# A change to a kernel

A Trainium2 kernel in raw Bass. Each change is traced through the code before it is run; then its result is given, and at the end why.

## The inputs

From the reference program:

~~~python
kernel_name = 'mk_conv_attn_hybrid_d2_conv_nchw256_r4_57004c'
~~~

The reference program's inputs, by name, type and shape:

~~~text
x: float32 [8, 64, 56, 56]
L0_conv_weight: float32 [64, 576]
L1_attn_Wq: float32 [64, 64]
L1_attn_bq: float32 [64]
L1_attn_Wk: float32 [64, 64]
L1_attn_bk: float32 [64]
L1_attn_Wv: float32 [64, 64]
L1_attn_bv: float32 [64]
L1_ffn_gate_w: float32 [64, 16]
L1_ffn_gate_b: float32 [16]
L1_ffn_w1: float32 [16, 64, 128]
L1_ffn_w2: float32 [16, 64, 128]
L1_ffn_w3: float32 [16, 128, 64]
~~~

## The kernel

This version passes the check below. Parts that the changes do not touch are left out, as marked.

~~~python
import concourse.bass as bass
from concourse import mybir
from contextlib import ExitStack
f32 = mybir.dt.float32
f32r = mybir.dt.float32r
i32 = mybir.dt.int32
u32 = mybir.dt.uint32
ALU = mybir.AluOpType
ACT = mybir.ActivationFunctionType
AX = mybir.AxisListType
BATCHES, CHANNELS, SIDE = 8, 64, 56
TOKENS = SIDE * SIDE
ROWS = 8
CHUNK = ROWS * SIDE
CHUNKS = TOKENS // CHUNK
ALL = BATCHES * CHUNKS
TILE = 112
PER = CHUNK // TILE
TILES = TOKENS // TILE
# ... lines 20 to 22 left out
EXPERTS, HIDDEN, TOP = 16, 128, 2
SLOTS = 128
SORTED_MOST = TOP * TOKENS // SLOTS + EXPERTS - 1
SLICE = -(-SORTED_MOST // CHUNKS)
PAIRS = SLICE // 2
SORTED_TILES = SLICE * CHUNKS
DIGIT = EXPERTS.bit_length() - 1
LAST_PAIRS = -(-(SORTED_MOST - SLICE * (CHUNKS - 1)) // 2)
ALL_PAIRS = PAIRS * (CHUNKS - 1) + LAST_PAIRS
FX_PARTS = ((0, 3), (3, PAIRS))
# ... lines 33 to 53 stand in the diff
GROUP = 4
Z_AFTER = 2
PROBS = 6
SHIFT = 26
# ... lines 58 to 63 stand in the diff
    def __call__(self, instruction, apart=False):
        instruction.then_inc(self.sem, 1)
        self.count += 1
        (wait_apart if apart else type(self.engine).wait_ge)(self.engine, self.sem, ONE + self.start + self.count)
class At:
    def __init__(self, u, c):
        self.u, self.c, self.static = u, c, isinstance(c, int)
        self.n = CHUNKS * u + c
        self.attends = 0 <= u < BATCHES
        self.ahead = self.attends and not (u == BATCHES - 1 and self.static and c == CHUNKS - 1)
# ... lines 74 to 113 stand in the diff
    sorted_x = [scratch(f"sorted_x{p}", (2 * ALL_PAIRS * SLOTS, 2 * CHANNELS)) for p in range(2)]
    sorted_y = [scratch(f"sorted_y{p}", (2 * ALL_PAIRS * SLOTS, CHANNELS)) for p in range(2)]
    kept = scratch("kept", (ALL, TILE, PER * CHANNELS))
    x_v = x.rearrange("b c h w -> b c (h w)")
    out_v = out.rearrange("b c h w -> b c (h w)")
    ctx = ExitStack()
    with ctx:
        def sb(name, shape, dt=f32):
            return ctx.enter_context(nc.sbuf_tensor(name, shape, dt))
# ... lines 123 to 126 left out
        before = sb("before", [TILE, TILE])
# ... lines 128 to 143 left out
        w12 = [sb(f"w12_{part}", [128, EXPERTS, 2 * HIDDEN], f32r) for part in ("hi", "lo")]
        w3s = sb("w3s", [HIDDEN, EXPERTS, CHANNELS])
# ... lines 146 to 151 left out
            sb(f"gn_{n}", [128, 1]) for n in ("mean", "d", "q", "e", "var", "rstd", "bias")]
# ... lines 153 to 174 left out
        xn2 = sb("xn2", [TILE, TILES, 2, CHANNELS], f32r)
# ... lines 176 to 182 left out
        gates = sb("gates", [TILE, 4, 2, TILES])
# ... lines 184 to 198 left out
        slot = sb("slot", [TILE, 4, TOP, TILES], u32)
        fx = sb("fx", [SLOTS, SLICE, 2, CHANNELS])
        fxT = sb("fxT", [128, 2 * SLOTS], f32r)
        th = sb("th", [SLOTS, 2, HIDDEN])
# ... lines 203 to 215 stand in the diff
        ps_m = [pb(f"ps_m{i}", [128, 512]) for i in range(2)]
        ps_o = pb("ps_o", [128, 512])
        ps_x = pb("ps_x", [128, 512])
# ... lines 219 to 221 left out
        names = """weights_in w12_in w_twice wt_done wt_ready aug_link aug_ready qk_prod_done qk_hi_ready qk_ready consts pool_chain
            w12_link w12_ready image_in w3_in x_st_in stats_done gn_link gn_mean_ready gn_mean_done gn_dev_ready gn_var_done
            gn_var_ready gn_rstd_ready gn_scale_ready xh_in xg_ready border_ready
            conv_done xconv_ready tt_done tok_ready ln_link ln_var ln_rstd xn_link xn_ready xt_done
            q_done q_ready k_ready
            qa_ready max_done max_red maxneg_ready shiftT_done shift_ready s_done p_ready pv_done
# ... lines 228 to 235 stand in the diff
        def cols(c):
            return bass.ds(c * CHUNK, CHUNK)
        def tiles(c):
            return bass.ds(c * PER, PER)
# ... lines 240 to 246 left out
        def _(sp):
            sp.wait_ge(started, 1)
# ... lines 249 to 260 left out
            for half in range(2):
                sp.dma_start(gate_s[64 * half:64 * half + 64, :], gate_w).then_inc(s["weights_in"], 16)
            def load_halo(b, c, count):
                wait_apart(sp, s["xconv_ready"], ONE + count)
                for half in range(2):
                    rows = halo(At(b - 1, c), half)
                    first = c * ROWS - 1 + half + rows.start
# ... lines 268 to 270 left out
                for half in range(2):
                    sp.dma_start(x_now[64 * half:64 * half + 64, :],
                                 x_v[b, :, bass.ds(c * CHUNK + half * (CHUNK // 2), CHUNK // 2)]).then_inc(s["xh_in"], 16)
            def load_slice(at, part):
                nxt = At(at.next_u, at.next_c) if at.static else None
                active, b, c, count = (at.active("experts"), at.batch("experts"), at.chunk("experts") + 1, PAIRS) \
                    if nxt is None else \
                    (nxt.active("experts"), nxt.batch("experts"), nxt.chunk("experts"), nxt.pair_count())
# ... lines 279 to 295 stand in the diff
                    wait_apart(sp, s["stats_done"], ONE + n)
# ... lines 297 to 307 stand in the diff
                    load_halo(0, 0, 0)
                if at.u == -1:
                    for pair in [at.c, at.c + 1] if at.static and at.c == CHUNKS - 1 else [at.c]:
                        wait_apart(sp, s["w12_ready"], ONE + pair)
                        for half in range(2):
                            for m, w in enumerate((w1, w2)):
                                sp.dma_start((th, up)[m][64 * half:64 * half + 64],
                                             w[bass.ds(pair * 2, 2)].rearrange("e c h -> c e h")).then_inc(s["w12_in"], 16)
                if at.active("post"):
                    r = at.index("post")
                    wait_apart(sp, s["o_used"], ONE + r + 1)
                    sp.dma_start(kept[bass.ds(r, 1)].rearrange("a p c -> (a p) c"),
                                 t_now[:].rearrange("p a c -> p (a c)")).then_inc(s["t_out_dma"], 16)
                if at.active("pre") and following is not None:
# ... lines 322 to 356 stand in the diff
            chain = Link(pool, s["pool_chain"], 0)
            chain(g.memset(ident[:], 0.0))
# ... lines 359 to 384 left out
            chain(g.memset(wk_a[:, 0, 0:1], 0.0))
            chain(g.memset(w_out[:], 0.0))
# ... lines 387 to 427 stand in the diff
            def norm2(at):
# ... lines 429 to 437 stand in the diff
            iterations(pool, body)
        @block.scalar
        def _(act):
            a = nc.scalar
            act.wait_ge(started, 1)
            def normed(at):
                n = at.index("pre")
                act.wait_ge(s["gn_scale_ready"], ONE + at.batch("pre") + 1)
# ... lines 446 to 455 left out
                a.activation(tok_held[:], tok[:, tiles(at.c), :], ACT.Copy).then_inc(s["held"], 1)
            def tokens(at):
                n = at.index("pre")
                if at.attends:
                    act.wait_ge(s["held"], ONE + at.n + 1)
# ... lines 461 to 464 left out
            def turned(at):
                n = at.index("pre")
                act.wait_ge(s["xt_done"], ONE + n + 1)
                a.activation(k_a[at.batch("pre") % 2][:, cols(at.c)], ps_y[:, 0:CHUNK], ACT.Copy).then_inc(s["k_ready"], 1)
            def turned2(at):
# ... lines 470 to 473 left out
            def gate_exp(at):
                r = at.index("post")
# ... lines 476 to 483 stand in the diff
            def expert(at, name, pair):
                f = at.pairs_before() + pair
                if name == "fx":
                    act.wait_ge(s["fx_t_done"], ONE + f + 1)
                    act.wait_ge(s["h_done"], ONE + f)
                    a.activation(fxT[:], ps_z[:, 0:2 * SLOTS], ACT.Copy).then_inc(s["fxT_ready"], 1)
# ... lines 490 to 496 stand in the diff
                    act.wait_ge(s["y_done"], ONE + f)
                    a.activation(hidT[:], (ps_z if at.attends else ps_m[0])[:, 0:2 * SLOTS], ACT.Copy).then_inc(s["ht_ready"], 1)
# ... lines 499 to 510 stand in the diff
                    .then_inc(s["qa_ready"], 1)
            def next_shift(n):
                wait_apart(act, s["shiftT_done"], ONE + n + 1)
# ... lines 514 to 519 stand in the diff
                        a.activation(prob[(at.n * TILES + i) % PROBS][:], ps_s[i % 2][0:TILE, 0:CHUNK], ACT.Exp).then_inc(s["p_ready"], 1)
                    if i == Z_AFTER and at.active("post"):
                        act.wait_ge(s["pv_done"], ONE + at.index("post") * TILES + TILES)
                        act.wait_ge(s["outp_done"], ONE + at.index("post"))
                        a.activation(z_s[:], ps_o[:, 0:CHUNK], ACT.Copy).then_inc(s["z_ready"], 1)
# ... lines 525 to 533 stand in the diff
                        next_shift(at.n + 1)
                if at.u == -1 and at.static and at.c == CHUNKS - 1:
                    next_queries(0)
                    next_shift(0)
            iterations(act, body)
        @block.vector
        def _(dve):
# ... lines 541 to 582 left out
            def stats(at):
# ... lines 584 to 624 left out
            def norm1(at):
                n = at.index("pre")
                dve.wait_ge(s["tok_ready"], ONE + n + 1)
                layer_norm(Link(dve, s["ln_link"], n * 5), tok[:, tiles(at.c), :], "ln_var", ln_c, ln_s)
# ... lines 629 to 639 left out
            def next_queries(n):
                dve.wait_ge(s["qa_ready"], ONE + n + 1)
                here = bass.ds(n % 2, 1)
# ... lines 643 to 654 left out
            def attended(at):
# ... lines 656 to 658 left out
                dve.wait_ge(s["held"], ONE + r + 1)
# ... lines 660 to 668 left out
            def norm2(at):
                r = at.index("post")
                dve.wait_ge(s["o_used"], ONE + r + 1)
# ... lines 672 to 679 stand in the diff
                link(v.tensor_tensor(ln2_c[:], ln2_c[:], ln2_s[:, 3, :].unsqueeze(2).to_broadcast([TILE, PER, CHANNELS]),
                                     ALU.mult))
                link(v.tensor_copy(hi, ln2_c[:]))
                v.tensor_tensor(lo, ln2_c[:], hi.bitcast(f32), ALU.subtract).then_inc(s["r_xn_ready"], 1)
            def gate(at):
                r, b, here = at.index("post"), at.batch("post"), tiles(at.chunk("post"))
                dve.wait_ge(s["logit_done"], ONE + r + 1)
                link = Link(dve, s["r_link"], r * 4)
                v.tensor_tensor(logit[:], ps_y[0:TILE, 0:PER * EXPERTS].rearrange("p (t e) -> p t e", e=EXPERTS),
                                gate_bb[:].unsqueeze(1).to_broadcast([TILE, PER, EXPERTS]), ALU.add)\
                    .then_inc(s["logit_used"], 1)
                wait_apart(dve, s["logit_used"], ONE + r + 1)
# ... lines 692 to 704 left out
            def gates_of(at):
                r, b, here = at.index("post"), at.batch("post"), tiles(at.chunk("post"))
# ... lines 707 to 725 left out
                v.tensor_tensor(flat3(upto), flat3(upto), ps_y[0:TILE, 0:EXPERTS * TILES], ALU.add).then_inc(s["rank_ready"], 1)
# ... lines 727 to 759 left out
            route_links = {}
            def expert(at, name, pair):
# ... lines 762 to 794 stand in the diff
                        reduces(at.n + 1, range(done, reach))
                        done = reach
# ... lines 797 to 805 stand in the diff
                        route_pick(b)
                    if routes and i in ROUTE:
                        ROUTE[i](b, link)
                    if i == NEXT_QUERIES and at.ahead:
                        next_queries(at.n + 1)
                    if i == MAX_TO and at.ahead:
                        max_total(at.n + 1)
                assert not routes or link.count == 25, link.count
                if at.u == -1 and at.static and at.c == CHUNKS - 1:
                    next_queries(0)
                    reduces(0, range(TILES))
                    max_total(0)
                    expert_weights(CHUNKS)
            iterations(dve, body)
        @block.tensor
        def _(pe):
# ... lines 822 to 869 left out
            def weigh(n, u, first):
                if first == 0:
                    pe.wait_ge(s["z_ready"], ONE + n)
                for i in range(first, first + GROUP):
                    pe.wait_ge(s["p_ready"], ONE + n * TILES + (i + 1))
# ... lines 875 to 877 left out
            class Bank:
                def __init__(self):
                    self.readers = []
                def take(self, *readers):
                    for name, count in self.readers:
# ... lines 883 to 888 stand in the diff
                pe.wait_ge(s["xg_ready"], ONE + n + 1)
                pe.wait_ge(s["border_ready"], ONE + edges(n))
# ... lines 891 to 898 left out
            def tokens(at):
                n = at.index("pre")
                bank_y.take(("tok_ready", n + 1))
                wait_apart(pe, s["xconv_ready"], ONE + n + 1)
# ... lines 903 to 905 left out
            def turned(at):
# ... lines 907 to 919 left out
            def attended(at):
# ... lines 921 to 927 left out
            def turned2(at):
# ... lines 929 to 934 left out
            def gate(at):
                r = at.index("post")
                bank_y.take(("logit_used", r + 1))
                for j in range(PER):
# ... lines 939 to 946 stand in the diff
                    last = t.transpose(ps_y[:, j * TILE:(j + 1) * TILE], t_out[:, j, :], ident[0:TILE, 0:TILE])
                last.then_inc(s["c_t_done"], 1)
            def mean(at):
# ... lines 950 to 967 left out
            picked = {}
            def expert(at, name, pair):
                f = at.pairs_before() + pair
                if name == "fx":
                    if pair == FX_PARTS[0][0]:
                        pe.wait_ge(s["fx_a_in"], ONE + (at.index("experts") + 1) * 16)
                    if pair == FX_PARTS[1][0]:
                        pe.wait_ge(s["fx_b_in"], ONE + (at.batch("experts") * (CHUNKS - 1) + at.chunk("experts") + 1) * 16)
                    if pair == 0:
                        pe.wait_ge(s["w3_in"], ONE + 16)
                        pe.wait_ge(s["experts_ready"], ONE + at.batch("experts") + 1)
# ... lines 979 to 982 left out
                    last.then_inc(s["fx_t_done"], 1)
                    for part, (first, last) in enumerate(FX_PARTS):
                        if pair == first:
                            code = pe.value_load(
# ... lines 987 to 1000 stand in the diff
                    (bank_z if at.attends else bank_turn).take(("ht_ready", f + 1))
                    pe.wait_ge(s["hid_ready"], ONE + f + 1)
# ... lines 1003 to 1005 left out
                    last.then_inc(s["ht_done"], 1)
                elif name == "down":
                    (bank_x if at.attends else bank_down).take(("fy_ready", f + 1))
# ... lines 1009 to 1032 stand in the diff
                    reach = max_reach(i)
                    if at.ahead:
                        maxima(at.n + 1, at.next_u, range(done, min(done + 1, reach)))
                    first = i - 1 - GROUP
                    if i % GROUP == 1 and first >= 0 and at.attends:
                        weigh(at.n, at.u, first)
                    if i == 1 and at.active("post"):
                        weigh(at.index("post"), at.batch("post"), TILES - GROUP)
                    if at.ahead:
                        maxima(at.n + 1, at.next_u, range(min(done + 1, reach), reach))
                        done = reach
                    if i == NEXT_QUERIES and at.ahead:
                        queries(at.n + 1, at.next_u, at.next_c)
# ... lines 1046 to 1054 stand in the diff
                    if routes and i == 15:
                        route_total(at.batch("post"))
                    if routes and i == 16:
                        route_rank(at.batch("post"))
                if at.u == -1 and at.static and at.c == CHUNKS - 1:
                    queries(0, 0, 0)
                    maxima(0, 0, range(TILES))
                    bank_y.take()
                    shift(0)
# ... lines 1064 to 1068 left out
def kernel(**inputs):
# ... lines 1070 to 1074 left out
    for name in INPUTS:
        a = np.ascontiguousarray(inputs[name])
        arrays[f"in_{name}"] = a
        args.append(nc.dram_tensor(f"in_{name}", a.shape, mybir.dt.from_np(a.dtype), kind="ExternalInput").ap())
    args.append(nc.dram_tensor("out_x", (BATCHES, CHANNELS, SIDE, SIDE), f32, kind="ExternalOutput").ap())
    build(nc, *args)
    return run_bass_kernel_spmd(nc, [arrays], core_ids=[0]).results[0]["out_x"]
~~~

## The check

Each version is built for the chip and then run in the instruction-level simulator with its race detector on. The run must end, and the outputs must be finite and agree with the reference within bounds. A version can fail by a data race, a semaphore race, a deadlock, NaN or inf, wrong values, a read of memory that it has not written, or a refusal by the build. The simulator fills memory that was never written with NaN and refuses most reads of bytes that still belong to an earlier tile.

## Change 1, to the kernel above

~~~diff
--- before.py
+++ after.py
@@ -33,21 +33,22 @@
 OCOLS = CHANNELS + 1
 GN_EPS, LN_EPS = 1e-5, 1e-5
 ONE = 1
-ZEROS = 2 * 16 * CHUNKS
+ROWS_MOVED = 16 * TOP * PER
 assert SLICE % 2 == 0 and TOKENS % CHUNK == 0 and 0 < LAST_PAIRS <= FX_PARTS[0][1]
-LAG = {"pre": -CHUNKS, "post": 1, "scatter": 1 + CHUNKS, "experts": 1 + 2 * CHUNKS, "combine": 1 + 3 * CHUNKS}
+LAG = {"pre": -CHUNKS, "post": 1, "experts": CHUNKS + 4}
+SCATTERS = ((0,), (1, 2, 3), (4, 5, 6), (), (), (), ())
+COMBINES = {4: (0, 1), 5: (2, 3), 6: (4, 5), 7: (6,)}
+COMBINE_AT, COMBINED_AT = (11, 19), (12, 21)
+LAST = ALL + 2 * CHUNKS
 STEPS = [(2, "pre", "normed"),
          (4, "post", "attended"), (4, "post", "residual"), (4, "post", "norm2"), (4, "pre", "conv"), (4, "pre", "convolved"),
          (6, "held", "hold"), (7, "pre", "tokens"), (7, "post", "apply2"), (8, "post", "turned2"), (8, "pre", "norm1"),
          (10, "post", "gate"), (11, "post", "picked"), (12, "post", "gate_exp"), (12, "pre", "apply1"),
-         (13, "post", "gates"), (14, "pre", "turned"), (19, "combine", "combine"), (21, "combine", "combined"), (21, "stats", "stats"),
+         (13, "post", "gates"), (14, "pre", "turned"), (21, "stats", "stats"),
          (22, "stats", "mean"), (23, "stats", "deviation"), (24, "stats", "variance"), (25, "stats", "scale")]
 EXPERT_STEPS = sorted(
     (at + 5 * g, order, name, g) for g in range(PAIRS) for at, order, name in
     ((1, 1, "fx"), (3, 3, "hidden"), (3, 4, "gated"), (5, 0, "turn"), (7, 2, "down")))
-EXPERT_STEPS_ALONE = sorted(
-    (at + 4 * g, order, name, g) for g in range(PAIRS) for at, order, name in
-    ((0, 0, "fx"), (3, 0, "hidden"), (3, 1, "gated"), (5, 0, "turn"), (8, 1, "down")))
 NEXT_QUERIES = 0
 KEYS = slice(1, CHANNELS)
 MAX_FROM, MAX_TO = 2, 25
@@ -58,6 +59,8 @@
 def wait_apart(engine, sem, value):
     engine.wait_ge(sem, value)
     engine.nop(nofuse=True)
+def moved(count, parity):
+    return (count + 1 - parity) // 2 * ROWS_MOVED
 class Link:
     def __init__(self, engine, sem, start):
         self.engine, self.sem, self.start, self.count = engine, sem, start, 0
@@ -74,40 +77,54 @@
         self.next_u = u + 1 if self.static and c == CHUNKS - 1 else u
         self.next_c = 0 if self.static and c == CHUNKS - 1 else c + 1
     def index(self, stage):
-        first = CHUNKS * self.u - LAG[stage] + (self.c if self.static else 1)
-        last = first if self.static else first + CHUNKS - 3
-        if last < 0:
-            return 0
-        if first >= ALL:
-            return ALL
-        return CHUNKS * self.u - LAG[stage] + self.c
+        return min(max(self.n - LAG[stage], 0), ALL)
     def active(self, stage):
         if stage == "held":
             return self.attends
         if stage == "stats":
             return 0 <= self.u + 2 < BATCHES
-        first = CHUNKS * self.u - LAG[stage] + (self.c if self.static else 1)
-        return 0 <= first < ALL
+        return 0 <= self.n - LAG[stage] < ALL
+    def scatters(self):
+        return [CHUNKS * (self.u - 1) + c for c in SCATTERS[self.c]] if 0 <= self.u - 1 < BATCHES else []
+    def combines(self):
+        image, place = (self.u - 3, 7) if self.c == 0 else (self.u - 2, self.c)
+        chunks = COMBINES[place] if place in COMBINES and 0 <= image < BATCHES else ()
+        return [(slot + len(COMBINE_AT) - len(chunks), CHUNKS * image + c) for slot, c in enumerate(chunks)]
+    def stores(self):
+        if self.attends:
+            return [self] if self.active("experts") else []
+        ends = self.n == ALL + LAG["experts"] - 1
+        return [At(*divmod(n, CHUNKS)) for n in range(self.n - 1, self.n + ends) if ALL <= n < ALL + LAG["experts"]]
+    def combined_before(self):
+        return sum(len(At(*divmod(n, CHUNKS)).combines()) for n in range(self.n))
     def batch(self, stage):
-        return (CHUNKS * self.u - LAG[stage] + (self.c if self.static else 1)) // CHUNKS
+        return (self.n - LAG[stage]) // CHUNKS
     def pair_count(self):
         return LAST_PAIRS if self.static and self.chunk("experts") == CHUNKS - 1 else PAIRS
     def pairs_before(self):
         index = self.index("experts")
-        if isinstance(index, int):
-            return index // CHUNKS * ALL_PAIRS + index % CHUNKS * PAIRS
-        return self.batch("experts") * ALL_PAIRS + self.chunk("experts") * PAIRS
+        return index // CHUNKS * ALL_PAIRS + index % CHUNKS * PAIRS
     def chunk(self, stage):
         return self.index(stage) - CHUNKS * self.batch(stage)
+def alone_pairs():
+    bodies = [At(*divmod(n, CHUNKS)) for n in range(ALL, ALL + LAG["experts"])]
+    return [(at, pair) for at in bodies for pair in range(at.pair_count())]
+def expert_steps(at):
+    if at.attends:
+        return [(i, name, at, pair) for i, _, name, pair in EXPERT_STEPS
+                if at.active("experts") and pair < at.pair_count()]
+    steps, pairs = [], alone_pairs()
+    here = [k for k, (mine, _) in enumerate(pairs) if mine.n == at.n]
+    if here and here[-1] == len(pairs) - 1:
+        here += [len(pairs) + k for k in range(3)]
+    for place, k in enumerate(here):
+        for name, behind in (("fx", 0), ("hidden", 1), ("gated", 1), ("down", 3), ("turn", 2)):
+            if 0 <= k - behind < len(pairs):
+                steps.append((1 + 4 * place, name) + pairs[k - behind])
+    return steps
 def iterations(engine, body):
-    for u in range(-2, BATCHES + 4):
-        if u == -2:
-            body(At(u, CHUNKS - 1))
-        elif u < BATCHES + 3:
-            for c in range(CHUNKS):
-                body(At(u, c))
-        else:
-            body(At(u, 0))
+    for n in range(-CHUNKS - 1, LAST + 1):
+        body(At(*divmod(n, CHUNKS)))
 def build(nc, x, conv_w, wq, bq, wk, bk, wv, bv, gate_w, gate_b, w1, w2, w3, out):
     def scratch(name, shape):
         return nc.dram_tensor(name, shape, f32, kind="Internal").ap()
@@ -203,13 +220,12 @@
         up = sb("up", [SLOTS, 2, HIDDEN])
         hid = sb("hid", [SLOTS, 2, HIDDEN])
         hidT = sb("hidT", [HIDDEN, 2 * SLOTS])
-        fy = sb("fy", [SLOTS, SLICE, CHANNELS])
+        fy = [sb(f"fy{p}", [SLOTS, SLICE, CHANNELS]) for p in range(2)]
         spare = (w3s[:].rearrange("p e c -> p (e c)"),
                  fx[:].rearrange("p t a c -> p (t a c)"))
         first_image = [at[:, half * CHUNK:(half + 1) * CHUNK] for at in spare for half in range(2)] + [z_s[:], xn2T[:], x_st[:]]
-        got1 = sb("got1", [TILE, PER, CHANNELS])
-        got2 = sb("got2", [TILE, PER, CHANNELS])
-        tc = sb("tc", [TILE, PER, CHANNELS])
+        got = [[sb(f"got{p}_{m}", [TILE, PER, CHANNELS]) for m in range(TOP)] for p in range(2)]
+        tc = [sb(f"tc{p}", [TILE, PER, CHANNELS]) for p in range(2)]
         t_out = sb("t_out", [TILE, PER, 128])
         out_s = sb("out_s", [CHANNELS, CHUNK])
         ps_s = [pb(f"ps_s{i}", [128, 512]) for i in range(2)]
@@ -228,8 +244,8 @@
             z_ready outp_done o_link o_used t_out_dma
             ln2_link r_var r_rstd xn2_link r_xn_ready r_t_done r_t_ready logit_done r_link gates_link logit_used gate_d_ready gate_e_ready
             gate_ready picks_ready total_done total_ready rank_done rank_ready rt_link slots_ready experts_ready
-            held scattered fx_a_in fx_b_in fx_t_done fxT_ready h_done th_ready f_link hid_ready ht_done
-            ht_ready y_done fy_ready fy_out gathered tc_in c_link c_ready c_t_done out_ready
+            held zeroed scattered0 scattered1 fx_a_in fx_b_in fx_t_done fxT_ready h_done th_ready f_link hid_ready ht_done
+            ht_ready y_done fy_ready fy_out gathered0 gathered1 tc_in0 tc_in1 c_link c_ready c_t_done out_ready
             stored""".split()
         s = {n: ctx.enter_context(nc.semaphore(n)) for n in names}
         block = ctx.enter_context(nc.Block())
@@ -279,17 +295,17 @@
                 first, last = FX_PARTS[part]
                 if active and first < count:
                     if part == 0:
-                        wait_apart(sp, s["scattered"], ZEROS + (b + 1) * (16 * TOP * TILES))
+                        for parity in range(2):
+                            wait_apart(sp, s[f"scattered{parity}"], moved((b + 1) * CHUNKS, parity))
                     if at.active("experts"):
                         wait_apart(sp, s["fx_t_done"], ONE + at.pairs_before() + min(last, at.pair_count()))
                     last = min(last, count)
                     sp.dma_start(fx[:, 2 * first:2 * last, :, :].rearrange("p t a c -> p t (a c)"),
                                  sorted_x[b % 2][bass.ds((c * SLICE + 2 * first) * SLOTS, 2 * (last - first) * SLOTS)]
                                  .rearrange("(t p) c -> p t c", p=SLOTS)).then_inc((s["fx_a_in"], s["fx_b_in"])[part], 16)
-            def store_out(at):
-                k = at.index("combine")
+            def store_out(k):
                 wait_apart(sp, s["out_ready"], ONE + k + 1)
-                sp.dma_start(out_v[at.batch("combine"), :, cols(at.chunk("combine"))], out_s[:]).then_inc(s["stored"], 16)
+                sp.dma_start(out_v[k // CHUNKS, :, cols(k % CHUNKS)], out_s[:]).then_inc(s["stored"], 16)
             def body(at, following=None):
                 if at.active("stats") and at.u > -2:
                     n = at.n + 2 * CHUNKS
@@ -297,11 +313,11 @@
                     for half in range(2):
                         sp.dma_start(x_st[64 * half:64 * half + 64, :], x_v[at.u + 2, :, cols(at.c)])\
                             .then_inc(s["x_st_in"], 16)
-                if at.active("combine"):
-                    k = at.index("combine")
-                    wait_apart(sp, s["c_ready"], ONE + k)
-                    sp.dma_start(tc[:].rearrange("p a c -> p (a c)"),
-                                 kept[bass.ds(k, 1)].rearrange("a p c -> (a p) c")).then_inc(s["tc_in"], 16)
+                for _, k in at.combines():
+                    if k >= 1:
+                        wait_apart(sp, s["c_ready"], ONE + k - 1)
+                    sp.dma_start(tc[k % 2][:].rearrange("p a c -> p (a c)"),
+                                 kept[bass.ds(k, 1)].rearrange("a p c -> (a p) c")).then_inc(s[f"tc_in{k % 2}"], 16)
                 if at.u == -2:
                     sp.wait_ge(s["stats_done"], ONE + CHUNKS)
                     sp.dma_start(w3s[:], w3.rearrange("e h c -> h e c")).then_inc(s["w3_in"], 16)
@@ -322,35 +338,26 @@
                     b, c = following
                     load_halo(b, c, at.index("pre") + 1)
                 load_slice(at, 0)
-                if at.active("combine") and at.attends:
-                    store_out(at)
                 load_slice(at, 1)
-                if at.active("combine") and not at.attends:
-                    store_out(at)
-                if at.active("experts"):
-                    many = 2 * at.pair_count()
-                    wait_apart(sp, s["fy_ready"], ONE + at.pairs_before() + at.pair_count())
-                    if at.batch("experts") >= 2:
-                        wait_apart(sp, s["gathered"], ZEROS + (at.batch("experts") - 1) * (16 * TOP * TILES))
-                    sp.dma_start(sorted_y[at.batch("experts") % 2][bass.ds(at.chunk("experts") * (SLICE * SLOTS), many * SLOTS)]
-                                 .rearrange("(t p) c -> p t c", p=SLOTS), fy[:, 0:many, :]).then_inc(s["fy_out"], 16)
-            body(At(-2, CHUNKS - 1))
-            for u in range(-1, BATCHES + 4):
-                if u == BATCHES + 3:
-                    body(At(u, 0))
-                    break
-                body(At(u, 0), (u + 1, 1))
-                for c in range(1, CHUNKS - 2):
-                    body(At(u, c), (u + 1, c + 1))
-                five = At(u, CHUNKS - 2)
-                body(five, (u + 1, CHUNKS - 1))
-                body(At(u, CHUNKS - 1), (u + 2, 0) if u + 2 < BATCHES else None)
+                for _, k in at.combines():
+                    store_out(k)
+                for mine in at.stores():
+                    e, b, many = mine.index("experts"), mine.batch("experts"), 2 * mine.pair_count()
+                    wait_apart(sp, s["fy_ready"], ONE + mine.pairs_before() + mine.pair_count())
+                    if b >= 2:
+                        for parity in range(2):
+                            wait_apart(sp, s[f"gathered{parity}"], moved((b - 1) * CHUNKS, parity))
+                    sp.dma_start(sorted_y[b % 2][bass.ds(mine.chunk("experts") * (SLICE * SLOTS), many * SLOTS)]
+                                 .rearrange("(t p) c -> p t c", p=SLOTS), fy[e % 2][:, 0:many, :]).then_inc(s["fy_out"], 16)
+            for n in range(-CHUNKS - 1, LAST + 1):
+                at, nxt = [At(*divmod(m, CHUNKS)) for m in (n, n + 1)]
+                body(at, (nxt.u + 1, nxt.c) if n >= -CHUNKS and nxt.u + 1 < BATCHES else None)
             sp.wait_ge(s["stored"], ONE + 16 * ALL)
         @block.gpsimd
         def _(pool):
             g = nc.gpsimd
             for n in names:
-                if n not in ("scattered", "gathered"):
+                if n not in ("zeroed", "scattered0", "scattered1", "gathered0", "gathered1"):
                     g.sem_inc(s[n], 1)
             g.sem_inc(started, 1)
             pool.wait_ge(started, 1)
@@ -387,41 +394,42 @@
             for half in range(2):
                 chain(g.memset(w_out[64 * half:64 * half + 1, CHANNELS:OCOLS], 1.0))
             chain(g.memset(t_out[:, :, CHANNELS:128], 0.0))
-            chain(g.memset(fy[:], 0.0))
+            chain(g.memset(fy[0][:], 0.0))
             g.memset(gn_q[:], 0.0).then_inc(s["consts"], 1)
             for p in range(2):
                 for c in range(CHUNKS):
                     many = min(SLICE, 2 * ALL_PAIRS - c * SLICE)
                     for half in range(2):
                         g.dma_start(sorted_x[p][c * SLICE * SLOTS:(c * SLICE + many) * SLOTS, half * CHANNELS:(half + 1) * CHANNELS]
-                                    .rearrange("(t p) c -> p t c", p=SLOTS), fy[:, 0:many, :])\
-                            .then_inc((s["scattered"], s["gathered"])[p], 16)
-            pool.wait_ge(s["scattered"], ZEROS + 0)
-            pool.wait_ge(s["gathered"], ZEROS + 0)
-            def scatter(at):
-                m, b = at.index("scatter"), at.batch("scatter")
+                                    .rearrange("(t p) c -> p t c", p=SLOTS), fy[0][:, 0:many, :])\
+                            .then_inc(s["zeroed"], 16)
+            pool.wait_ge(s["zeroed"], 4 * 16 * CHUNKS)
+            def scatter(m):
+                b, c = divmod(m, CHUNKS)
                 wait_apart(pool, s["slots_ready"], ONE + b + 1)
-                wait_apart(pool, s["scattered"], ZEROS + m * (16 * TOP * PER))
+                if m >= 2:
+                    wait_apart(pool, s[f"scattered{m % 2}"], m // 2 * ROWS_MOVED)
                 wait_apart(pool, s["r_xn_ready"], ONE + m + 1)
                 if b >= 2:
                     wait_apart(pool, s["fx_a_in"], ONE + (b - 1) * CHUNKS * 16)
                     wait_apart(pool, s["fx_b_in"], ONE + (b - 1) * (CHUNKS - 1) * 16)
-                for j in range(at.chunk("scatter") * PER, (at.chunk("scatter") + 1) * PER):
+                for j in range(c * PER, (c + 1) * PER):
                     for k in range(TOP):
                         g.indirect_dma_start(
                             out=sorted_x[b % 2], out_offset=bass.IndirectOffsetOnAxis(ap=slot[:, b % 4, k, j:j + 1], axis=0),
-                            in_=xn2[:, j, :, :].bitcast(f32).rearrange("p a c -> p (a c)"), in_offset=None).then_inc(s["scattered"], 16)
-            def gather(at):
-                k, b = at.index("combine"), at.batch("combine")
+                            in_=xn2[:, j, :, :].bitcast(f32).rearrange("p a c -> p (a c)"), in_offset=None).then_inc(s[f"scattered{m % 2}"], 16)
+            def gather(k):
+                b, c = divmod(k, CHUNKS)
                 wait_apart(pool, s["fy_out"], ONE + (b + 1) * CHUNKS * 16)
-                wait_apart(pool, s["c_ready"], ONE + k)
+                if k >= 1:
+                    wait_apart(pool, s["c_ready"], ONE + k - 1)
                 wait_apart(pool, s["slots_ready"], ONE + b + 1)
                 for j in range(PER):
-                    tile = at.chunk("combine") * PER + j
-                    for m, got in enumerate((got1, got2)):
+                    tile = c * PER + j
+                    for m in range(TOP):
                         g.indirect_dma_start(
-                            out=got[:, j, :], out_offset=None, in_=sorted_y[b % 2],
-                            in_offset=bass.IndirectOffsetOnAxis(ap=slot[:, b % 4, m, tile:tile + 1], axis=0)).then_inc(s["gathered"], 16)
+                            out=got[k % 2][m][:, j, :], out_offset=None, in_=sorted_y[b % 2],
+                            in_offset=bass.IndirectOffsetOnAxis(ap=slot[:, b % 4, m, tile:tile + 1], axis=0)).then_inc(s[f"gathered{k % 2}"], 16)
             def norm1(at):
                 wait_apart(pool, s["ln_var"], ONE + at.index("pre") + 1)
                 g.tensor_tensor(ln_s[:, 3, :], ln_s[:, 2, :], minus_half[0:TILE, :], ALU.pow).then_inc(s["ln_rstd"], 1)
@@ -429,9 +437,18 @@
                 wait_apart(pool, s["r_var"], ONE + at.index("post") + 1)
                 g.tensor_tensor(ln2_s[:, 3, :], ln2_s[:, 2, :], minus_half[0:TILE, :], ALU.pow).then_inc(s["r_rstd"], 1)
             def body(at):
-                for stage, name in (("scatter", scatter), ("post", norm2), ("pre", norm1), ("combine", gather)):
-                    if at.active(stage):
-                        name(at)
+                early = at.scatters() if at.c else []
+                early = early[:1] if at.attends else early
+                for m in early:
+                    scatter(m)
+                if at.active("post"):
+                    norm2(at)
+                if at.active("pre"):
+                    norm1(at)
+                for _, k in at.combines():
+                    gather(k)
+                for m in at.scatters()[len(early):]:
+                    scatter(m)
                 if at.active("stats") and at.static and at.c == CHUNKS - 1:
                     wait_apart(pool, s["gn_var_ready"], ONE + at.u + 3)
                     g.tensor_tensor(gn_rstd[:], gn_var[:], minus_half[:, 0:1], ALU.pow).then_inc(s["gn_rstd_ready"], 1)
@@ -476,8 +493,7 @@
                 act.wait_ge(s["gate_d_ready"], ONE + r + 1)
                 act.wait_ge(s["gate_ready"], ONE + r)
                 a.activation(gate_e[:], gate_d[:], ACT.Exp).then_inc(s["gate_e_ready"], 1)
-            def combined(at):
-                k = at.index("combine")
+            def combined(k):
                 act.wait_ge(s["c_t_done"], ONE + k + 1)
                 act.wait_ge(s["stored"], ONE + k * 16)
                 a.activation(out_s[:], ps_y[0:CHANNELS, 0:CHUNK], ACT.Copy).then_inc(s["out_ready"], 1)
@@ -490,7 +506,7 @@
                 elif name == "hidden":
                     act.wait_ge(s["h_done"], ONE + f + 1)
                     act.wait_ge(s["hid_ready"], ONE + f)
-                    a.activation(th[:], ps_x[:].rearrange("p (t m h) -> p t m h", t=2, m=2)[:, :, 0, :],
+                    a.activation(th[:], (ps_x if at.attends else ps_s[f % 2])[:].rearrange("p (t m h) -> p t m h", t=2, m=2)[:, :, 0, :],
                                  ACT.Tanh, scale=0.5).then_inc(s["th_ready"], 1)
                 elif name == "turn":
                     act.wait_ge(s["ht_done"], ONE + f + 1)
@@ -499,12 +515,12 @@
                 elif name == "down":
                     act.wait_ge(s["y_done"], ONE + f + 1)
                     if pair == 0:
-                        act.wait_ge(s["fy_out"], ONE + at.index("experts") * 16)
-                    a.activation(fy[:, 2 * pair:2 * pair + 2, :],
+                        act.wait_ge(s["fy_out"], ONE + max(at.index("experts") - 1, 0) * 16)
+                    a.activation(fy[at.index("experts") % 2][:, 2 * pair:2 * pair + 2, :],
                                  (ps_x if at.attends else ps_m[1])[:, 0:2 * CHANNELS].rearrange("p (t c) -> p t c", c=CHANNELS),
                                  ACT.Copy, scale=0.5).then_inc(s["fy_ready"], 1)
             events = {"normed": normed, "hold": hold, "tokens": tokens, "turned": turned,
-                      "turned2": turned2, "gate_exp": gate_exp, "combined": combined}
+                      "turned2": turned2, "gate_exp": gate_exp}
             def next_queries(n):
                 act.wait_ge(s["q_done"], ONE + n + 1)
                 a.activation(q_a[:, bass.ds(n % 2, 1), :].rearrange("p a c -> p (a c)"), ps_y[:, 0:CHUNK], ACT.Copy)\
@@ -514,6 +530,7 @@
                 a.activation(q_a[0:1, bass.ds(n % 2, 1), :].rearrange("p a c -> p (a c)"), ps_y[0:1, 0:CHUNK], ACT.Copy)\
                     .then_inc(s["shift_ready"], 1)
             def body(at):
+                experts = expert_steps(at)
                 for i in range(TILES):
                     if at.attends:
                         act.wait_ge(s["s_done"], ONE + at.n * TILES + (i + 1))
@@ -525,9 +542,12 @@
                     for step, stage, name in STEPS:
                         if step == i and name in events and at.active(stage):
                             events[name](at)
-                    for step, _, name, pair in (EXPERT_STEPS if at.attends else EXPERT_STEPS_ALONE):
-                        if step == i and at.active("experts") and pair < at.pair_count():
-                            expert(at, name, pair)
+                    for place, k in at.combines():
+                        if i == COMBINED_AT[place]:
+                            combined(k)
+                    for step, name, mine, pair in experts:
+                        if step == i:
+                            expert(mine, name, pair)
                     if i == NEXT_QUERIES and at.ahead:
                         next_queries(at.n + 1)
                     if i == SHIFT and at.ahead:
@@ -672,8 +692,8 @@
                 layer_norm(Link(dve, s["ln2_link"], r * 5), t_now[:], "r_var", ln2_c, ln2_s)
             def apply2(at):
                 r = at.index("post")
-                if at.active("scatter"):
-                    dve.wait_ge(s["scattered"], ZEROS + (at.index("scatter") + 1) * (16 * TOP * PER))
+                if r >= CHUNKS:
+                    dve.wait_ge(s[f"scattered{(r - CHUNKS) % 2}"], ((r - CHUNKS) // 2 + 1) * ROWS_MOVED)
                 dve.wait_ge(s["r_rstd"], ONE + r + 1)
                 link = Link(dve, s["xn2_link"], r * 2)
                 hi, lo = [xn2[:, tiles(at.chunk("post")), part, :] for part in range(2)]
@@ -762,33 +782,35 @@
                 f = at.pairs_before() + pair
                 if name == "gated":
                     dve.wait_ge(s["th_ready"], ONE + f + 1)
-                    both = ps_x[:].rearrange("p (t m h) -> p t m h", t=2, m=2)
+                    both = (ps_x if at.attends else ps_s[f % 2])[:].rearrange("p (t m h) -> p t m h", t=2, m=2)
                     v.scalar_tensor_tensor(out=up[:], in0=th[:], scalar=1.0, in1=both[:, :, 0, :],
                                            op0=ALU.add, op1=ALU.mult).then_inc(s["f_link"], 1)
                     dve.wait_ge(s["f_link"], ONE + f + 1)
                     dve.wait_ge(s["ht_done"], ONE + f)
                     v.tensor_tensor(hid[:], up[:], both[:, :, 1, :], ALU.mult).then_inc(s["hid_ready"], 1)
-            def combine(at):
-                k, b = at.index("combine"), at.batch("combine")
-                dve.wait_ge(s["gathered"], ZEROS + (k + 1) * (16 * TOP * PER))
-                dve.wait_ge(s["tc_in"], ONE + (k + 1) * 16)
+            def combine(k):
+                b, c = divmod(k, CHUNKS)
+                dve.wait_ge(s[f"gathered{k % 2}"], (k // 2 + 1) * ROWS_MOVED)
+                dve.wait_ge(s[f"tc_in{k % 2}"], ONE + (k // 2 + 1) * 16)
                 link = Link(dve, s["c_link"], k * 2)
-                for m, got in enumerate((got1, got2)):
-                    last = v.tensor_tensor(got[:], got[:], gates[:, b % 4, m, tiles(at.chunk("combine"))].unsqueeze(2)
+                first, second = got[k % 2]
+                for m in range(TOP):
+                    last = v.tensor_tensor(got[k % 2][m][:], got[k % 2][m][:], gates[:, b % 4, m, tiles(c)].unsqueeze(2)
                                            .to_broadcast([TILE, PER, CHANNELS]), ALU.mult)
                 link(last)
-                link(v.tensor_tensor(got1[:], got1[:], got2[:], ALU.add))
+                link(v.tensor_tensor(first[:], first[:], second[:], ALU.add))
                 dve.wait_ge(s["c_t_done"], ONE + k)
-                v.tensor_tensor(t_out[:, :, 0:CHANNELS], tc[:], got1[:], ALU.add).then_inc(s["c_ready"], 1)
+                v.tensor_tensor(t_out[:, :, 0:CHANNELS], tc[k % 2][:], first[:], ALU.add).then_inc(s["c_ready"], 1)
             events = {"normed": border, "convolved": conv, "norm1": norm1,
                       "apply1": apply1, "residual": attended, "norm2": norm2, "apply2": apply2, "picked": gate,
-                      "gates": gates_of, "combine": combine,
+                      "gates": gates_of,
                       "stats": stats, "deviation": last_of_image(deviation), "scale": last_of_image(scale)}
             def body(at):
                 routes = at.static and at.c == 0 and at.active("post")
                 b = at.batch("post")
                 done = 0
                 link = Link(dve, s["rt_link"], b * 25)
+                experts = expert_steps(at)
                 for i in range(TILES):
                     if at.ahead:
                         reach = max_reach(i)
@@ -797,9 +819,12 @@
                     for step, stage, name in STEPS:
                         if step == i and name in events and at.active(stage):
                             events[name](at)
-                    for step, _, name, pair in (EXPERT_STEPS if at.attends else EXPERT_STEPS_ALONE):
-                        if step == i and at.active("experts") and pair < at.pair_count():
-                            expert(at, name, pair)
+                    for place, k in at.combines():
+                        if i == COMBINE_AT[place]:
+                            combine(k)
+                    for step, name, mine, pair in experts:
+                        if step == i:
+                            expert(mine, name, pair)
                     if i == 3 and at.u == -1:
                         expert_weights(at.c)
                     if routes and i == 14:
@@ -883,6 +908,7 @@
                         wait_apart(pe, s[name], ONE + count)
                     self.readers = list(readers)
             bank_x, bank_y, bank_z, bank_turn, bank_down = Bank(), Bank(), Bank(), Bank(), Bank()
+            bank_h = [Bank(), Bank()]
             def conv(at):
                 n = at.index("pre")
                 bank_z.take(("xconv_ready", n + 1))
@@ -939,8 +965,7 @@
                     last = t.matmul(ps_y[0:TILE, j * EXPERTS:(j + 1) * EXPERTS], xn2T[:, j * TILE:(j + 1) * TILE],
                                     gate_s[:], start=True, stop=True)
                 last.then_inc(s["logit_done"], 1)
-            def combined(at):
-                k = at.index("combine")
+            def combined(k):
                 bank_y.take(("out_ready", k + 1))
                 wait_apart(pe, s["c_ready"], ONE + k + 1)
                 for j in range(PER):
@@ -987,14 +1012,14 @@
                                 codes[0:1, at.batch("experts") % 4, bass.ds(at.chunk("experts"), 1), part:part + 1]
                                 .rearrange("p a b -> p (a b)"), min_val=0, max_val=EXPERTS ** (2 * (last - first)) - 1)
                             for j in range(2 * (last - first)):
-                                picked[2 * first + j] = (code >> (j * DIGIT)) & (EXPERTS - 1)
+                                picked[2 * (f - pair + first) + j] = (code >> (j * DIGIT)) & (EXPERTS - 1)
                 elif name == "hidden":
-                    bank_x.take(("hid_ready", f + 1))
+                    (bank_x if at.attends else bank_h[f % 2]).take(("hid_ready", f + 1))
                     pe.wait_ge(s["fxT_ready"], ONE + f + 1)
                     for j in range(2):
                         for part in range(2):
-                            last = t.matmul(ps_x[:, j * 2 * HIDDEN:(j + 1) * 2 * HIDDEN], fxT[:, j * SLOTS:(j + 1) * SLOTS],
-                                            w12[part][:, bass.ds(picked[2 * pair + j], 1), :].rearrange("p a b -> p (a b)"),
+                            last = t.matmul((ps_x if at.attends else ps_s[f % 2])[:, j * 2 * HIDDEN:(j + 1) * 2 * HIDDEN], fxT[:, j * SLOTS:(j + 1) * SLOTS],
+                                            w12[part][:, bass.ds(picked[2 * f + j], 1), :].rearrange("p a b -> p (a b)"),
                                             start=(part == 0), stop=(part == 1))
                     last.then_inc(s["h_done"], 1)
                 elif name == "turn":
@@ -1009,24 +1034,29 @@
                     pe.wait_ge(s["ht_ready"], ONE + f + 1)
                     for j in range(2):
                         last = t.matmul((ps_x if at.attends else ps_m[1])[:, j * CHANNELS:(j + 1) * CHANNELS], hidT[:, j * SLOTS:(j + 1) * SLOTS],
-                                        w3s[:, bass.ds(picked[2 * pair + j], 1), :].rearrange("p a b -> p (a b)"),
+                                        w3s[:, bass.ds(picked[2 * f + j], 1), :].rearrange("p a b -> p (a b)"),
                                         start=True, stop=True)
                     last.then_inc(s["y_done"], 1)
             events = {"conv": conv, "tokens": tokens, "turned": turned,
-                      "attended": attended, "turned2": turned2, "gate": gate, "combined": combined, "mean": mean,
+                      "attended": attended, "turned2": turned2, "gate": gate, "mean": mean,
                       "variance": variance}
             def body(at):
-                pre, post, k = (at.index(n) for n in ("pre", "post", "combine"))
-                bank_x.readers = [("fy_ready", at.pairs_before())]
-                bank_z.readers = [("ht_ready", at.pairs_before()), ("xconv_ready", pre)]
-                bank_turn.readers = [("ht_ready", at.pairs_before()), ("max_red", ALL * TILES)]
-                bank_down.readers = [("fy_ready", at.pairs_before()), ("max_red", ALL * TILES)]
-                bank_y.readers = [] if at.attends and not (at.static and at.c == 0) else \
-                    [("k_ready", pre), ("logit_used", post), ("out_ready", k),
-                     ("rank_ready", min(max(at.u - (at.static and at.c == 0), 0), BATCHES)),
+                pre, post = (at.index(n) for n in ("pre", "post"))
+                if at.n <= ALL:
+                    bank_x.readers = [("fy_ready", at.pairs_before())]
+                    bank_z.readers = [("ht_ready", at.pairs_before()), ("xconv_ready", pre)]
+                if at.n == ALL:
+                    for bank in bank_h:
+                        bank.readers = [("p_ready", ALL * TILES)]
+                    for bank in (bank_turn, bank_down):
+                        bank.readers = [("max_red", ALL * TILES)]
+                bank_y.readers = [] if at.attends and at.c else \
+                    [("k_ready", pre), ("logit_used", post), ("out_ready", at.combined_before()),
+                     ("rank_ready", min(max(at.u - (at.c == 0), 0), BATCHES)),
                      ("gn_var_ready", min(max(at.u + 2, 0), BATCHES))]
                 routes = at.static and at.c == 0 and at.active("post")
                 done = 0
+                experts = expert_steps(at)
                 for i in range(TILES):
                     if at.attends:
                         scores(at, i)
@@ -1046,9 +1076,12 @@
                     for step, stage, name in STEPS:
                         if step == i and name in events and at.active(stage):
                             events[name](at)
-                    for step, _, name, pair in (EXPERT_STEPS if at.attends else EXPERT_STEPS_ALONE):
-                        if step == i and at.active("experts") and pair < at.pair_count():
-                            expert(at, name, pair)
+                    for place, k in at.combines():
+                        if i == COMBINED_AT[place]:
+                            combined(k)
+                    for step, name, mine, pair in experts:
+                        if step == i:
+                            expert(mine, name, pair)
                     if i == SHIFT and at.ahead:
                         bank_y.take()
                         shift(at.n + 1)
~~~

### Trace

1. Hunks in order.
- Constants: `ZEROS` goes and `ROWS_MOVED` = 16*2*4 = 128 appears. `LAG["experts"]` becomes 11. The tables `SCATTERS` and `COMBINES` are new, and `LAST` = 70.
- `moved` counts finished work per parity.
- `At`: clamped `index`, plus `scatters`, `combines`, `stores`, `combined_before`. The tail pipeline is `alone_pairs` and `expert_steps`.
- Buffers: `fy`, `got` and `tc` are doubled.
- Semaphores: `zeroed`, `scattered0/1`, `gathered0/1`, `tc_in0/1`. `fy_out` stays single.
- SP: slice loads, `tc` loads, `store_out(k)` and the `fy` stores.
- Pool: zeroing, `scatter(m)`, `gather(k)` and body order.
- ACT: `combined(k)`, tail `hidden` from `ps_s[f % 2]`, and the `down` wait and target.
- DVE: `apply2`, `gated` and `combine` counts.
- PE: `bank_h`, `picked` keyed by f, and the bank readers.

2. Geometry. CHUNKS=7, TILES=28, ALL=56, SLICE=10, PAIRS=5, LAST_PAIRS=2, ALL_PAIRS=32. Experts chunk e runs in body n=e+11. Image 0 therefore takes n=11..17 and the last chunk, 55, takes n=66. Combines of image b sit at u=b+2, c=4,5,6 and u=b+3, c=0; for image 7 they are n=67,68,69,70. `LAST` = 70 reaches the last one.

3. Zeroing. There are 2*7*2 = 28 DMAs of 16, or 448, and `pool.wait_ge(s["zeroed"], 4 * 16 * CHUNKS)` waits for 448. `zeroed` is excluded from the initial `sem_inc`, so the number is exact. The source `fy[0]` is memset through `chain`, which waits. `fy[1]` is not memset, but a store reads `fy[e % 2][:, 0:many, :]` with many = 2*pair_count, and the `down` copies write exactly those tiles. Nothing unwritten is read.

4. Scatter and its users. Image 0 is scattered at n=7 (chunk 0), n=8 (1,2,3) and n=9 (4,5,6). `load_slice` for n=11 runs at n=10 and waits `moved(7, 0)` = 4*128 and `moved(7, 1)` = 3*128. Chunks 0,2,4,6 and 1,3,5 give those counts. Scatter m waits `m // 2 * ROWS_MOVED` on its own parity, so two scatters with one semaphore never overlap. `apply2` at r=7 waits `scattered0` >= 128, which is chunk 0 of the earlier image. This holds.

5. `tc_in`. The load of k waits `c_ready` >= 1+k-1, so combine k-2 is finished, and combine k-2 waited for its own load. On each parity only one load is outstanding, so `ONE + (k // 2 + 1) * 16` can be met by one set of increments only. `gathered0/1` follows the same argument.

6. Does `fy_out` have the same protection? The ACT wait before the first write of chunk e is now `act.wait_ge(s["fy_out"], ONE + max(at.index("experts") - 1, 0) * 16)`. Values:
- e=0 and e=1: 1, already met.
- e=2: 17, meant as "store 0 has landed", because `fy[0]` is reused.
- e=3: 33, meant as stores 0 and 1.

SP issues store e after `wait_apart(sp, s["fy_ready"], ...)` for chunk e. Store 1 needs `fy_ready` for chunk 1's five pairs. Those ACT copies waited only for `fy_out` >= 1. SP's waits between stores 0 and 1 concern other work; for b=0 the `gathered` wait is skipped. On the printed lines SP has no wait on `fy_out` before issuing store 1.

7. Consequence where nothing else shows the earlier store landed. Two stores can then both be in flight, both adding up to 16 to `fy_out`. A value meant for the first alone can then be made from part of one store and part of the next. The Trainium skill's page "DMA: Bandwidth & Descriptors" describes exactly this: two DMAs in flight sharing one semaphore let a later DMA's early engine completions fill the count. It also says completion is not FIFO per issuing engine. The single queue therefore does not order them. The old line waited `index * 16`, all previous stores, which kept one store outstanding; the double buffer removes that chain. ACT could then also overwrite a half of `fy` while its store still reads it. A middle trip, e=5 with wait 65, has the same form.

8. Does the gather wait on `fy_out` suffer too? For b=0 it wants 1+112. Store 7 comes in body n=18 after `store_out(0)` and `store_out(1)`, which depend through `out_ready`, `c_ready` and `gathered0` on that gather. Store 7 is ordered behind it, so this wait is sound.

9. `stores` in the tail. For n=56..65 it returns n-1 (nothing at 56). At n=66, `ends` is True: range(65, 67) gives 65 and 66. At n=67, `ends` is False: range(66, 67) gives 66, and `ALL <= n < ALL + LAG["experts"]` is 56 <= 66 < 67, true. Chunk 55 is stored twice. The second store writes `sorted_y[1]` rows from 7680, after `out_ready` for k=50. Gather 51 waits `fy_out` >= 897 and `slots_ready`, both already met, and `c_ready` >= 51. It reads `sorted_y[1]` with nothing ordering it against the second store. That is a DRAM race if the gather reads one of those rows, although the bytes are equal.

10. Tail pipeline. Body 66 has two pairs plus three drain places, at steps 1,5,9,13,17, all below 28. `picked` is keyed by 2*f on both sides, so hidden work of the preceding body finds its own entry. `bank_h` starts with `p_ready` at ALL*TILES, and `hidden` f waits `hid_ready` f-1 on its bank, since the two banks alternate. DVE reads the bank after `th_ready`. No conflict appears.

11. Space grows by 2560 bytes for `fy`, 2048 for `got` and 1024 for `tc` per partition. The total cannot be formed because allocations are left out.

12. Weighing. Two faults stand: `fy_out` shared by two stores in flight, and a duplicated final store with nothing ordering it against the last gathers. Both are missing orderings rather than value errors. The first is met earlier, and is a wait that increments of different DMAs can meet. The forecast is a semaphore race, with a data race as the alternative.

Verdict before the run: it fails with a semaphore race (chance of passing: 8 in 100).

### Result

The version failed with a semaphore race.

~~~text
SemaphoreRace: Activation (I-13372) waits for semaphore $195 fy_out >= 737, which can be met by SP (I-1802) (incremented it to 737) and also by SP (I-1816) (incremented it to 753): on hardware the wait may pass after either.
~~~

## Trying a fix

Steps 6 and 7 found it: Activation's 737 is `ONE + 46 * 16`, the wait of chunk 47, while store 46 raises `fy_out` to 753. Each store must follow its predecessor's landing; SP can ensure that. Step 9's second store of chunk 55 goes too.

~~~diff
--- before.py
+++ after.py
@@ -95,5 +95,5 @@
             return [self] if self.active("experts") else []
         ends = self.n == ALL + LAG["experts"] - 1
-        return [At(*divmod(n, CHUNKS)) for n in range(self.n - 1, self.n + ends) if ALL <= n < ALL + LAG["experts"]]
+        return [At(*divmod(n, CHUNKS)) for n in range(self.n - 1, self.n + ends) if ALL <= n and self.n < ALL + LAG["experts"]]
     def combined_before(self):
         return sum(len(At(*divmod(n, CHUNKS)).combines()) for n in range(self.n))
@@ -345,4 +345,5 @@
                     e, b, many = mine.index("experts"), mine.batch("experts"), 2 * mine.pair_count()
                     wait_apart(sp, s["fy_ready"], ONE + mine.pairs_before() + mine.pair_count())
+                    wait_apart(sp, s["fy_out"], ONE + e * 16)
                     if b >= 2:
                         for parity in range(2):
~~~

Store e is issued only after `fy_out` shows stores 0 to e-1 landed, so an increment that a wait leaves uncounted follows those it counted, in Activation and in the gathers. Both halves of `fy` stay in use. No deadlock arises: SP waits only for a store that it has already issued. Body 67 now stores nothing, leaving 56 stores and the final count 897. A different race in the tail, hidden so far, is the main risk. Chance of passing: 77 in 100.

The patched version deadlocked.

~~~text
DeadlockException: Deadlock detected!
simulate(): machine quiescent with 5 timeline(s) still parked — deadlock:
  Core 0: PE waits for DVE, DVE waits for PL, PL waits for SP, SP waits for PE.
  Core 0: PE is stuck at I-53286 (EventSemaphore, just before kernel.py:973): c_ready (Sem201) is 43 and must be >= 44. DVE I-24030 (TensorTensor, kernel.py:804) would add 1, but comes 5 instructions after I-24023, where DVE is stuck; 13 more instructions would add to it.
  Core 0: DVE is stuck at I-24023 (EventSemaphore, just before kernel.py:799): gathered0 (Sem196) is 2688 and must be >= 2816. PL I-5819 (DMACopy, kernel.py:431) would add 16, but comes 4 instructions after I-5812, where PL is stuck; 55 more instructions would add to it.
[cut]
~~~

### A second try, on top of the first

The first fault is gone; a deadlock it hid now shows. `c_ready` lacks combine 42. `gathered0` is 21 * 128 = 2688 and needs 22 * 128 = 2816, so Pool has not gathered chunk 42. That gather, in body 60, wants `fy_out` at 1 + 49 * 16 = 785, hence store 48. In the tail, `stores` puts store 48 in SP's body 60, after `load_slice(at, 1)`. Its wait on `fx_t_done` needs the fifth fx, at step 17, while PE is held at step 12 in `combined(42)`. SP's own line is cut, but "SP waits for PE" fits this. `store_out(42)`, also ahead of the store, would close a second cycle. The tail must store between the two slice loads; attending bodies must keep their order, since their last down comes at step 27.

~~~diff
--- before.py
+++ after.py
@@ -339,7 +339,8 @@
                     load_halo(b, c, at.index("pre") + 1)
                 load_slice(at, 0)
-                load_slice(at, 1)
-                for _, k in at.combines():
-                    store_out(k)
+                if at.attends:
+                    load_slice(at, 1)
+                    for _, k in at.combines():
+                        store_out(k)
                 for mine in at.stores():
                     e, b, many = mine.index("experts"), mine.batch("experts"), 2 * mine.pair_count()
@@ -351,4 +352,8 @@
                     sp.dma_start(sorted_y[b % 2][bass.ds(mine.chunk("experts") * (SLICE * SLOTS), many * SLOTS)]
                                  .rearrange("(t p) c -> p t c", p=SLOTS), fy[e % 2][:, 0:many, :]).then_inc(s["fy_out"], 16)
+                if not at.attends:
+                    load_slice(at, 1)
+                    for _, k in at.combines():
+                        store_out(k)
             for n in range(-CHUNKS - 1, LAST + 1):
                 at, nxt = [At(*divmod(m, CHUNKS)) for m in (n, n + 1)]
~~~

In body 60 the first slice load needs fx only up to step 9, and chunk 48's downs come at steps 5 and 9, before PE's combine at 12. Store 48 then goes out, and the gather can run. In body 59, store 47 needs a down at step 1 of body 60; the first part of slice 49 is already loaded for it. The part-1 loads still precede their users. Remaining risk: another tail fault not yet reached. Chance of passing: 80 in 100.

The patched version passed the check.

The run confirms both patches together: no race or deadlock remains in the simulator; the version was not run on a chip. Body 67's dropped store was never tested alone. The patch cures both faults but adds more order than needed: "Each store must follow its predecessor's landing" is too strong, since one semaphore per half of `fy` would do. Two stores in flight are given up. "No deadlock arises" held for the new wait only.

## Why change 1 failed

The Trainium skill's page "DMA: Bandwidth & Descriptors" gives the rule: DMAs in flight that share a semaphore can fill each other's count. A chip could therefore overwrite `fy` under a running store. Before the change, each chunk's first copy waited for all earlier stores.

The second rule is that a queue must issue a store before anything that waits for its reader. Formerly the store of chunk 48 came in body 63, a body before gather 42.

The trace in hindsight. The forecast was right; steps 6 and 7 decided it. The message confirms the shared count at chunk 47 rather than the earlier chunk 2; why it names that chunk is not settled by the printed text.

Step 8 closes the gather wait too early: "so this wait is sound" is argued for b=0 alone. For image 6 the tail issues the store too late, and the run after the first try deadlocked there. Step 12's "Two faults stand" therefore misses one: an order that closes a circle.

Step 9's duplicate store follows from `range(self.n - 1, self.n + ends)` at 67. The patched version removes it, but no run reported it, so the race that the step predicts is untested.

The growth figures of step 11 hold; only the total rests on left-out allocations.

To carry over. When a double buffer lets a second DMA start before the first has landed, check that no wait for the first alone can be met in part by the second's increments; a wait for the full count of both is safe. Recheck each wait in the drain bodies, where stores are issued one body later.
